# Attention with low-rank embedding, then a routed mixture-of-experts feed-forward

A Trainium2 kernel in raw Bass, and a series of changes to it. Each change is traced through the code, then its result is given.

The kernel runs an attention phase and then a feed-forward phase, each over 16 groups of 512 tokens, with one program per engine and semaphores between them. In the attention phase a turn has 16 steps; `MIDWAY` and `END` list which products the tensor engine places in the `work` banks of PSUM at each step, and the scalar and vector engines read them out. `split_ar` prepares `ar` from gathered rows in `gath` one group ahead, and counts its own steps on `ar_split`. In the feed-forward phase each group has 2 shared and 32 expert units: the tensor engine fills `ps_g` and `ps_u`, the scalar engine squares, the vector engine's `linear` and `weigh` form `t`, and `hidden_hi` and `hidden_lo` split `t` into two float32r parts for the next product. Loops use `Fori` for the middle groups and plain Python calls for the ends, with counts written as multiples of the group number.

## The inputs

The reference program's inputs, by name, type and shape:

~~~text
x: int32 [64, 128]
L0_tok_base_weight: float32 [32000, 512]
L0_tok_lora_A: float32 [16, 32000]
L0_tok_lora_B: float32 [512, 16]
L0_attn_W_dq: float32 [512, 128]
L0_attn_W_uq: float32 [128, 512]
L0_attn_q_ln_g: float32 [128]
L0_attn_q_ln_b: float32 [128]
L0_attn_W_dkv: float32 [512, 128]
L0_attn_W_ukv: float32 [128, 1024]
L0_attn_kv_ln_g: float32 [128]
L0_attn_kv_ln_b: float32 [128]
L0_attn_W_o: float32 [512, 512]
L0_ffn_sw1: float32 [256, 512]
L0_ffn_swg: float32 [256, 512]
L0_ffn_sw2: float32 [512, 256]
L0_ffn_rw1: float32 [16, 256, 128]
L0_ffn_rwg: float32 [16, 256, 128]
L0_ffn_rw2: float32 [16, 128, 256]
L0_ffn_Wg: float32 [16, 512]
L0_ffn_Wdown: float32 [128, 512]
L0_ffn_Wup: float32 [512, 128]
L0_ffn_biases: float32 [16]
~~~

## The kernel

This version passes the check below. Parts that the changes do not touch are left out, as marked.

~~~python
import concourse.bass as bass
from concourse import mybir
from contextlib import ExitStack
F32 = mybir.dt.float32
F32R = mybir.dt.float32r
BF16 = mybir.dt.bfloat16
I32 = mybir.dt.int32
ALU = mybir.AluOpType
ACT = mybir.ActivationFunctionType
AX = mybir.AxisListType
P = 128
D = 512
DC = D // P
VOCAB, RANK = 32000, 16
HEADS = 16
DH = D // HEADS
HPC = P // DH
SEQS = 64
TILES = 4
TOK = TILES * P
GROUPS = SEQS // TILES
EPS = 1e-5
RSQRT_MAGIC = 0x5F3759DF
NEWTON_OPS = 4 + 3 * 4
MASKED = -1e30
W_DQKV = 0
W_UQ = W_DQKV + DC * 256
W_UK = W_UQ + D
W_UV = W_UK + D
W_O = W_UV + D
W_ATTN = W_O + DC * D
W_PIECES = (slice(0, W_UQ), slice(W_UQ, W_O), slice(W_O, W_ATTN))
def at_least(engine, semaphore, value):
    if not (isinstance(value, int) and value <= 0):
        engine.wait_ge(semaphore, value)
def wait_alone(engine, semaphore, value, passed):
    if not (isinstance(value, int) and value <= 0):
        engine.wait_ge(semaphore, value)
        engine.sem_inc(passed, 1)
def rsqrt_seed(dve, step, base, var, v, nhalf, bits, y):
    dve.tensor_scalar(v, var, EPS, None, ALU.add).then_inc(step, 1)
    dve.tensor_scalar(nhalf, var, EPS, -0.5, ALU.add, ALU.mult).then_inc(step, 1)
    dve.wait_ge(step, base + 1)
    dve.tensor_scalar(bits, v.bitcast(I32), 1, None, ALU.logical_shift_right).then_inc(step, 1)
    dve.wait_ge(step, base + 3)
    dve.tensor_scalar(y.bitcast(I32), bits, -1, RSQRT_MAGIC, ALU.mult, ALU.add).then_inc(step, 1)
def rsqrt_steps(pool, step, base, nhalf, t, y, passed, steps=range(3)):
    for k in steps:
        pool.wait_ge(step, base + 4 + 4 * k)
        pool.tensor_tensor(t, nhalf, y, ALU.mult).then_inc(step, 1)
        pool.wait_ge(step, base + 5 + 4 * k)
        pool.tensor_tensor(t, t, y, ALU.mult).then_inc(step, 1)
        wait_alone(pool, step, base + 6 + 4 * k, passed)
        pool.tensor_scalar(t, t, 1.5, None, ALU.add).then_inc(step, 1)
        pool.wait_ge(step, base + 7 + 4 * k)
        pool.tensor_tensor(y, y, t, ALU.mult).then_inc(step, 1)
def shift_of(pool, done, count, mean, y, t, shift, passed):
    pool.tensor_tensor(t, mean, y, ALU.mult).then_inc(done, 1)
    wait_alone(pool, done, 2 * count + 1, passed)
    pool.tensor_scalar(shift, t, -1.0, None, ALU.mult).then_inc(done, 1)
SLOTS = TILES * DC
INV_LAG, NORM_LAG, T_LAG, PV_LAG = 1, 1, 2, 4
MIDWAY = {1: (("art", 1), ("h", 0), ("h", 1)), 2: (("h", 2), ("v", 0)), 3: (("h", 3), ("q", 2)),
          4: (("v", 2),), 5: (("v", 3),), 7: (("out", 0), ("xt", 3)), 8: (("out", 1),),
          9: (("out", 2),), 14: (("k", 0),)}
END = {0: (("k", 1), ("art", 0)), 1: (("q", 1),), 2: (("v", 1),), 3: (("k", 2),),
       5: (("xt", 0), ("xt", 1)), 6: (("xt", 2),), 7: (("wd", 0), ("wd", 1)),
       9: (("q", 3), ("k", 3)), 10: (("out", 3),), 11: (("ct", 0), ("ct", 1)), 15: (("q", 0),)}
FRONT = ("art", "h", "xt", "wd", "ct")
STATS_AT, NORM_AT, C_NORM_AT = (2, 3), 5, 10
O_HI_AT = {11: 0, 14: 1, 0: 2, 4: 3}
O_LO_AT = {11: 0, 15: 1, 1: 2, 4: 3}
GATHER_AT, RSTD_AT, C_RSTD_AT = 5, 4, 9
INVERT_FIRST = (2, 4, 5, 7, 8, 9, 10, 11, 12, 14, 15)
ON_DVE = (("art", 1), ("q", 0), ("v", 1), ("v", 3))
K_ON_DVE = (2, 3, 1, 2)
SOON, LATER = ("k", "h", "ct", "v", "q", "art", "xt", "wd"), ("out",)
DRAINS = 2
def is_turn(n, which):
    return isinstance(n, int) and n == which
def has_part(n, part, i):
    if part == "out":
        return not (is_turn(n, -1) or is_turn(n, 0))
    if part in FRONT or (part in "qk" and i == 0):
        return not (is_turn(n, GROUPS - 1) or is_turn(n, GROUPS))
# ... lines 86 to 102 left out
def attention_phase(nc, table, tok, lora_b, w_attn, ln, h2):
    with ExitStack() as ctx:
        def sb(name, shape, dt):
            return ctx.enter_context(nc.sbuf_tensor(name, shape, dt))
        def pb(name, shape, dt):
            return ctx.enter_context(nc.psum_tensor(name, shape, dt))
        def sem(name):
            return ctx.enter_context(nc.semaphore(name))
# ... lines 111 to 202 left out
        block = ctx.enter_context(nc.Block())
        def full(engine, n, part, i):
            bank, before = place(n, part, i)
            engine.wait_ge(work_full[bank], before + 1)
        def empty(engine, n, part, i):
            bank, before = place(n, part, i)
            at_least(engine, work_free[bank], DRAINS * before)
        def drained(engine, n, part, i):
            bank, before = place(n, part, i)
            engine.wait_ge(work_free[bank], DRAINS * (before + 1))
        def bank_of(n, part, i):
            return work[:, place(n, part, i)[0], :]
        def was_read(instruction, n, part, i, drains=DRAINS):
            instruction.then_inc(work_free[place(n, part, i)[0]], drains)
        def slots_of(n):
            return range(0 if is_turn(n, -1) or is_turn(n, GROUPS) else SLOTS)
        def has_slot(n, slot):
            if slot < 0:
                return not (is_turn(n, -1) or is_turn(n, 0))
            return slot in slots_of(n)
        @block.sync
        def _(sp):
# ... lines 225 to 231 left out
            sp.dma_start(lora_hi[RANK:2 * RANK, :].bitcast(F32),
                         lora_lo[RANK:2 * RANK, :].bitcast(F32)).then_inc(lora_placed, 16)
            def turn(n):
                if has_part(n, "out", 0):
                    for t in range(TILES):
                        bank, before = place(n, "out", t)
                        wait_alone(sp, work_free[bank], DRAINS * (before + 1), sp_passed)
                        sp.dma_start(h2[bass.ds((n - 1) * TOK + t * P, P), :],
                                     res[:, t, :]).then_inc(stored[t], 16)
                if slots_of(n):
                    for t in range(TILES):
                        wait_alone(sp, stored[t], 16 * n, sp_passed)
                        wait_alone(sp, res_kept[t], 16 * (n + 1), sp_passed)
                        sp.dma_start(res[:, t, :], res_next[:, t, :]).then_inc(res_loaded[t], 16)
                if has_part(n, "h", 0):
                    for t in range(TILES):
                        bank, before = place(n, "h", t)
                        wait_alone(sp, work_free[bank], DRAINS * (before + 1), sp_passed)
                        wait_alone(sp, res_loaded[t], 16 * (n + 1), sp_passed)
                        sp.dma_start(res_next[:, t, :], h[:, t, :]).then_inc(res_kept[t], 16)
# ... lines 252 to 289 left out
            def turn(n):
                ahead = has_part(n, "h", 0)
                for step in range(SLOTS):
                    if has_slot(n, step - NORM_LAG):
                        normalise_probs(n, step - NORM_LAG)
                    if step == GATHER_AT and ahead and not is_turn(n, GROUPS - 2):
                        wait_gathered(n + 1)
                        drained(pool, n, "h", TILES - 1)
                        gather(n + 2)
                        if is_turn(n, -1):
                            pool.wait_ge(w_lo_done, len(W_PIECES))
                            pool.memset(k_diag[:, :, :, :, :], 0.0).then_inc(k_zeroed, 1)
                    if step == RSTD_AT and ahead:
                        newton_of(2 * NEWTON_OPS * (n + 1), TILES)
                    if step == C_RSTD_AT and ahead:
                        newton_of(2 * NEWTON_OPS * (n + 1) + NEWTON_OPS, 2 * TILES)
# ... lines 306 to 314 left out
            def split_matmul(out, lhs, rhs, first, last):
                (a_hi, a_lo), (b_hi, b_lo) = lhs, rhs
                pe.matmul(out, a_hi, b_hi, start=first, stop=False)
                pe.matmul(out, a_hi, b_lo, start=False, stop=False)
                return pe.matmul(out, a_lo, b_hi, start=False, stop=last)
            def wts(col, n):
                return w_hi[:, col:col + n], w_lo[:, col:col + n]
# ... lines 322 to 422 left out
            def turn(n):
                for step in range(SLOTS):
                    if step > 0 and has_slot(n, step):
                        scores(n, step)
                    work_on(n, MIDWAY.get(step, ()))
                    if has_slot(n, step - T_LAG):
                        probs_turn(n, step - T_LAG)
                    if has_slot(n, step - PV_LAG):
                        heads_out(n, step - PV_LAG)
                    if step == 0 and has_slot(n, 0):
                        scores(n, 0)
                    work_on(n, END.get(step, ()))
# ... lines 435 to 444 left out
        def _(act):
# ... lines 446 to 487 left out
            def o_hi(n, m):
# ... lines 489 to 491 left out
                act.activation(oT_hi[:, m, :], ps_o[:, m % 2, :], ACT.Copy).then_inc(oT_hi_done, 1)
            def read_work(n, uses):
                for part, i in uses:
                    if part == "ct" and has_part(n, part, i):
                        c_hi(n, i)
                    elif (has_part(n, part, i) and part in ("art", "xt", "wd", "q", "k", "v")
                          and (part, i) not in ON_DVE):
                        full(act, n, part, i)
                        if part == "art":
                            ar_copy(n, i)
                        elif part == "xt":
                            x_hi(n, i)
                        elif part == "wd":
                            c_copy(n, i)
                        elif part == "q":
                            q_copy(n, i)
                        elif part == "k":
                            k_copy(n, i)
                        else:
                            v_copy(n, i)
            def turn(n):
                if not is_turn(n, -1):
                    read_work(n - 1, END[SLOTS - 1])
                for step in range(SLOTS):
                    if step > 0:
                        read_work(n, END.get(step - 1, ()))
                    if step in O_HI_AT and has_slot(n, 0 if O_HI_AT[step] < 2 else -1):
                        o_hi(n, O_HI_AT[step])
                    if has_slot(n, step):
                        exps(n, step)
                    read_work(n, MIDWAY.get(step, ()))
                    if has_slot(n, step - T_LAG):
                        pT_copy(n, step - T_LAG)
            for i, cols in enumerate(W_PIECES):
                act.wait_ge(w_loaded[i], 16)
                act.activation(w_hi[:, cols], raw[:, cols], ACT.Copy).then_inc(w_hi_done, 1)
            act.wait_ge(loaded, 16)
            turn(-1)
# ... lines 530 to 535 left out
        def _(dve):
            def split_ar(g):
                for t in range(TILES):
                    dve.wait_ge(gathered[t], 16 * (g + 1))
                dve.tensor_copy(ar[:, :, 0:RANK], gath[:, :, D:D + RANK]).then_inc(ar_split, 1)
                dve.tensor_copy(ar[:, :, RANK:2 * RANK], gath[:, :, D:D + RANK]).then_inc(ar_split, 1)
                dve.wait_ge(ar_split, 3 * g + 1)
                dve.tensor_tensor(ar[:, :, 2 * RANK:3 * RANK], gath[:, :, D:D + RANK],
                                  ar[:, :, 0:RANK].bitcast(F32), ALU.subtract).then_inc(ar_split, 1)
            def h_add(n, t):
                full(dve, n, "h", t)
# ... lines 547 to 549 left out
            def h_stat(n, t):
                drained(dve, n, "h", t)
                dve.bn_stats(stats[:, t, :], h[:, t, :]).then_inc(h_stats, 1)
# ... lines 553 to 565 left out
            def normalise(g):
                dve.wait_ge(newton, 2 * NEWTON_OPS * g + NEWTON_OPS)
                for t in range(TILES):
                    dve.tensor_scalar(xn[:, t, :], h[:, t, :], moments[:, t, 0:1], nw[:, 4, t:t + 1],
                                      ALU.subtract, ALU.mult).then_inc(xn_done, 1)
            def x_lo(n, t):
                dve.wait_ge(xT_hi_done, TILES * (n + 1) + t + 1)
# ... lines 573 to 584 left out
            def c_norm(n):
                dve.wait_ge(newton, 2 * NEWTON_OPS * (n + 2))
                for a in range(2 * TILES):
                    part = c[:, a // 2, (a % 2) * P:(a % 2 + 1) * P]
                    op = dve.tensor_scalar(part, part, cmoments[:, a, 0:1], nw[:, 4, a:a + 1],
                                           ALU.subtract, ALU.mult)
                op.then_inc(c_done, 1)
            def c_gain(n, j):
# ... lines 593 to 596 left out
                dve.tensor_scalar(cT[:, j, :], bank_of(n, "ct", j), gains[:, 2 * j:2 * j + 1],
                                  gains[:, 2 * j + 1:2 * j + 2], ALU.mult, ALU.add).then_inc(cT_done, 1)
            def c_lo(n, j):
                dve.wait_ge(cT_done, 2 * (n + 1) + 2)
# ... lines 601 to 624 left out
            def row_max(g, s):
                dve.wait_ge(scores_full, SLOTS * g + s + 1)
                dve.tensor_reduce(nmax[:, s % 4, :], ps_s[:, s % 2, :, :], AX.X, ALU.max,
                                  negate=True).then_inc(max_done, 1)
            def invert_total(n, s):
                dve.wait_ge(exp_done, SLOTS * n + s + 1)
                dve.reciprocal(inv[:, s % 4, :], total[:, s % 4, :]).then_inc(inv_done, 1)
            def o_lo(n, m):
                dve.wait_ge(oT_hi_done, DC * (n - (m >= 2)) + m + 1)
                dve.tensor_tensor(oT_lo[:, m, :], ps_o[:, m % 2, :], oT_hi[:, m, :].bitcast(F32),
                                  ALU.subtract).then_inc(oT_lo_done, 1)
            def read_work(n, uses, parts):
                for part, i in uses:
                    if has_part(n, part, i) and part in parts:
                        if part == "k":
                            k_copy(n, i)
                        elif part == "out":
                            add_out(n, i)
                        elif part == "h":
                            h_add(n, i)
                        elif (part, i) in ON_DVE:
                            full(dve, n, part, i)
                            if part == "v":
                                v_copy(n, i)
                            elif part == "q":
                                q_copy(n, i)
                            else:
                                ar_copy(n, i)
                        elif part == "xt":
                            x_lo(n, i)
                        elif part == "wd":
                            c_moment(n, i)
                            if i == 1:
                                c_seed(n + 1)
                        elif part == "ct":
                            c_gain(n, 1 - i)
            def turn(n):
                ahead = has_part(n, "h", 0)
                for step in range(SLOTS):
                    if step in INVERT_FIRST and has_slot(n, step - INV_LAG):
                        invert_total(n, step - INV_LAG)
                    if step > 0:
                        read_work(n, END.get(step - 1, ()), SOON)
                    elif not is_turn(n, -1):
                        read_work(n - 1, END[SLOTS - 1], SOON + LATER)
                    if has_slot(n, step):
                        row_max(n, step)
                    read_work(n, MIDWAY.get(step, ()), SOON + LATER)
                    read_work(n, END.get(step - 1, ()), LATER)
                    if ahead and step == C_NORM_AT:
                        c_norm(n)
                    if step not in INVERT_FIRST and has_slot(n, step - INV_LAG):
                        invert_total(n, step - INV_LAG)
                    if step in O_LO_AT and has_slot(n, 0 if O_LO_AT[step] < 2 else -1):
                        o_lo(n, O_LO_AT[step])
                    if ahead:
                        if step == 0:
                            split_ar(n + 1)
                        if step in STATS_AT:
                            h_stat(n, 2 * STATS_AT.index(step))
                            h_stat(n, 2 * STATS_AT.index(step) + 1)
                        if step == STATS_AT[1]:
                            h_moment(n + 1)
                            h_seed(n + 1)
                        if step == NORM_AT:
                            normalise(n + 1)
                        if ("ct", 0) in END.get(step - 1, ()):
                            c_lo(n, 0)
                            c_lo(n, 1)
            dve.memset(ar[:, :, :].bitcast(F32), 0.0).then_inc(ar_zeroed, 1)
            dve.wait_ge(tok_loaded, 16)
            dve.tensor_scalar(tok_neg[:, :], tok_raw[:, :], 0, VOCAB, ALU.is_lt, ALU.mult).then_inc(tok_step, 1)
            dve.wait_ge(tok_step, 1)
            dve.tensor_tensor(tok_fix[:, :], tok_raw[:, :], tok_neg[:, :], ALU.add).then_inc(tok_step, 1)
# ... lines 699 to 702 left out
            dve.tensor_copy(lora_hi[:, :], lora_raw[:, :]).then_inc(lora_split, 1)
            dve.wait_ge(lora_split, 1)
            dve.tensor_tensor(lora_lo[:, :], lora_raw[:, :], lora_hi[:, :].bitcast(F32),
                              ALU.subtract).then_inc(lora_split, 1)
            dve.wait_ge(ident_done, 2)
            dve.tensor_copy(ident_r[:, :], ident[:, :]).then_inc(ident_conv, 1)
            dve.tensor_copy(ident_b[:, :], ident[:, :]).then_inc(ident_conv, 1)
            for i, cols in enumerate(W_PIECES):
                dve.wait_ge(w_hi_done, i + 1)
                dve.tensor_tensor(w_lo[:, cols], raw[:, cols], w_hi[:, cols].bitcast(F32),
                                  ALU.subtract).then_inc(w_lo_done, 1)
            dve.wait_ge(loaded, 16)
            turn(-1)
            turn(0)
            with dve.Fori(1, GROUPS - 1) as n:
                turn(n)
            turn(GROUPS - 1)
            turn(GROUPS)
LAT, HID, EXPERTS, TOP = 128, 256, 16, 8
HC = HID // P
ROUTE_SCALE = 2.5
TAKEN = -1e30
F_DOWN = 0
F_S1 = F_DOWN + DC * LAT
F_SG = F_S1 + DC * HID
F_S2 = F_SG + DC * HID
F_UP = F_S2 + HC * D
F_EXP = F_UP + D
E_COLS = 2 * HID + HC * LAT
W_FFN = F_EXP + EXPERTS * E_COLS
PIECE = 1024
PIECES = W_FFN // PIECE
EARLY_PIECES = PIECES // 2
V_XT, V_LOGITS, V_XL, V_LT, V_WT, V_OUT = 0, 4, 5, 6, 7, 8
TURN_USES = 12
FIRST_USES = 8
UNITS = 2 * EXPERTS
ALL_UNITS = UNITS + HC
Y_LAG = 3
F_STATS, F_MOMENTS, F_SEED, F_RSTD, F_SHIFT, F_XN, F_XT = (
    (3, 5, 7, 9), 10, 11, (12, 13, 14), 15, (17, 18, 19, 20), (20, 23, 26, 29))
F_SPLIT = range(2, 2 + 2 * (PIECES - EARLY_PIECES), 2)
def ffn_phase(nc, h2, w_ffn, w_gate, biases, w_rows, out):
    with ExitStack() as ctx:
        def sb(name, shape, dt):
            return ctx.enter_context(nc.sbuf_tensor(name, shape, dt))
        def pb(name, shape, dt):
            return ctx.enter_context(nc.psum_tensor(name, shape, dt))
        def sem(name):
            return ctx.enter_context(nc.semaphore(name))
        f_hi = sb("f_hi", [P, W_FFN], F32R)
        f_lo = sb("f_lo", [P, W_FFN], F32R)
# ... lines 755 to 759 left out
        res = sb("fres", [P, TILES, D], F32)
        stats = sb("fstats", [P, TILES, 6], F32)
        moments = sb("fmoments", [P, TILES, 2], F32)
        nw = sb("fnw", [P, 5, TILES], F32)
        shift = sb("shift", [P, TILES], F32)
        xT_hi = sb("fxT_hi", [P, DC, TOK], F32R)
        xT_lo = sb("fxT_lo", [P, DC, TOK], F32R)
        xl_hi = sb("xl_hi", [P, TOK], F32R)
        xl_lo = sb("xl_lo", [P, TOK], F32R)
        sh_hi = sb("sh_hi", [P, HC, TOK], F32R)
        sh_lo = sb("sh_lo", [P, HC, TOK], F32R)
        square = sb("square", [P, 2, TOK], F32)
        t = sb("t", [P, 2, TOK], F32)
        t_hi = sb("t_hi", [P, 2, TOK], F32R)
        t_lo = sb("t_lo", [P, 2, TOK], F32R)
        acc_hi, acc_lo = t_hi[:, 0, :], t_lo[:, 0, :]
        logits = sb("logits", [2 * EXPERTS, TOK], F32)
        route = sb("route", [P, 6, TILES, EXPERTS], F32)
        top = sb("top", [P, TILES, TOP], F32)
        wsum = sb("wsum", [P, 2, TILES], F32)
        weights = sb("weights", [P, TILES, 2 * EXPERTS], F32)
        wT = sb("wT", [EXPERTS, TOK], F32)
        w_all = sb("w_all", [P, 2, TOK], F32)
        ps_g = pb("ps_g", [P, 2, TOK], F32)
        ps_u = pb("ps_u", [P, 2, TOK], F32)
        ps_y = pb("ps_y", [P, TOK], F32)
        work = pb("fwork", [P, 2, 512], F32)
        s_piece = [sem(f"piece{i}") for i in range(PIECES)]
        piece_hi = sem("piece_hi")
        piece_lo = sem("piece_lo")
        small_loaded = sem("small_loaded")
        f_zeroed = sem("f_zeroed")
        f_ident = sem("f_ident")
        small_step = sem("small_step")
        x_loaded = sem("x_loaded")
        fres_loaded = sem("fres_loaded")
        work_full = [sem(f"fwork_full{b}") for b in range(2)]
# ... lines 797 to 819 left out
        acc_hi_done = sem("acc_hi_done")
        acc_lo_done = sem("acc_lo_done")
        out_stored = sem("out_stored")
        dve_passed = sem("fdve_passed")
        sp_passed = sem("fsp_passed")
        pe_passed = sem("fpe_passed")
        ROUTE_OPS = 2 + 2 * TILES + 5
        block = ctx.enter_context(nc.Block())
        def piece(weights, i):
            return weights[:, i * PIECE:(i + 1) * PIECE]
        def staged(i):
            if i in (2, 3):
                return (square, t)[i - 2][:, :, :].rearrange("p b k -> p (b k)")
            return res[:, :, :].rearrange("p t d -> p (t d)")[:, (i % 2) * PIECE:(i % 2 + 1) * PIECE]
        def full(engine, half, k):
            engine.wait_ge(work_full[k % 2], half + k // 2 + 1)
        def empty(engine, half, k):
            at_least(engine, work_free[k % 2], half + k // 2)
        def drained(engine, half, k):
            engine.wait_ge(work_free[k % 2], half + k // 2 + 1)
        def front_half(g):
            if isinstance(g, int) and g == 0:
                return 0
            return (TURN_USES // 2) * (g - 1) + FIRST_USES // 2
        def out_half(g):
            return (TURN_USES // 2) * g + FIRST_USES // 2
        def out_use(g):
            return 0 if isinstance(g, int) and g == GROUPS - 1 else V_OUT
        @block.sync
        def _(sp):
# ... lines 850 to 867 left out
            def load_piece(i):
                if i >= 4:
                    sp.wait_ge(piece_lo, 1 + (i - 4 if i < 6 else i - 2))
                sp.dma_start(staged(i), piece(w_ffn, i)).then_inc(s_piece[i], 16)
            def store_rows(g):
                wait_drained(front_half(g), V_WT)
                sp.dma_start(w_rows[bass.ds(g * EXPERTS, EXPERTS), :], wT[:, :]).then_inc(rows_stored, 16)
            def spread(g, e):
                if e == 0:
                    wait_alone(sp, rows_stored, 16 * (g + 1), sp_passed)
                wait_alone(sp, t_done, UNITS * g + HC * (e - 1), sp_passed)
                sp.dma_start(w_all[:, e % 2, :], w_rows[bass.ds(g * EXPERTS + e, 1), :].to_broadcast(
                    [P, TOK])).then_inc(w_spread[e % 2], 16)
# ... lines 881 to 886 left out
            def group(g, more):
                if more:
                    load_x(g + 1, g)
                first = isinstance(g, int) and g == 0
                if not first:
                    load_res(g)
                for e in range(2, EXPERTS):
                    spread(g, e)
                    if first and EARLY_PIECES + e < PIECES:
                        load_piece(EARLY_PIECES + e)
                if first:
                    sp.wait_ge(piece_lo, PIECES)
                    load_res(g)
                if more:
                    store_rows(g + 1)
                    spread(g + 1, 0)
                    spread(g + 1, 1)
                store(g)
            group(0, True)
            with sp.Fori(1, GROUPS - 1) as g:
                group(g, True)
            group(GROUPS - 1, False)
            sp.wait_ge(out_stored, 16 * TILES * GROUPS)
        @block.gpsimd
        def _(pool):
            pool.memset(fident[:, :], 0.0).then_inc(f_ident, 1)
            pool.wait_ge(f_ident, 1)
            pool.affine_select(out=fident[:, :], in_=fident[:, :], compare_op=ALU.not_equal, fill=1.0,
                               base=0, pattern=[[-1, P]], channel_multiplier=1).then_inc(f_ident, 1)
            def hidden_lo(g, j):
                pool.wait_ge(t_hi_done, ALL_UNITS * g + j + 1)
                lo, hi = (sh_lo[:, j, :], sh_hi[:, j, :]) if j < HC else (t_lo[:, j % 2, :], t_hi[:, j % 2, :])
                pool.tensor_tensor(lo, t[:, j % 2, :], hi.bitcast(F32), ALU.subtract).then_inc(t_lo_done, 1)
            def group(g):
                for j in range(ALL_UNITS):
                    hidden_lo(g, j)
            group(0)
            with pool.Fori(1, GROUPS) as g:
                group(g)
        @block.tensor
        def _(pe):
            def split_matmul(o, lhs, rhs, first, last):
                (a_hi, a_lo), (b_hi, b_lo) = lhs, rhs
                pe.matmul(o, a_hi, b_hi, start=first, stop=False)
                pe.matmul(o, a_hi, b_lo, start=False, stop=False)
                return pe.matmul(o, a_lo, b_hi, start=False, stop=last)
            def wts(col, n):
                return f_hi[:, col:col + n], f_lo[:, col:col + n]
            def xs(m):
                return xT_hi[:, m, :], xT_lo[:, m, :]
            def x_turn(g, half, i):
# ... lines 938 to 963 left out
                                      logits[:, i * P:(i + 1) * P], fident[0:2 * EXPERTS, 0:2 * EXPERTS])
                mm.then_inc(work_full[V_LT % 2], 1)
            def weights_turn(g, half):
                k = V_WT
                pe.wait_ge(route_step, ROUTE_OPS * (g + 1))
                empty(pe, half, k)
                for i in range(TILES):
                    mm = pe.transpose(work[0:2 * EXPERTS, k % 2, i * P:(i + 1) * P], weights[:, i, :],
                                      fident[:, :])
                mm.then_inc(work_full[k % 2], 1)
            def shared(g, j):
                n = ALL_UNITS * g + j
                for bank, col, sem_free, sem_full in ((ps_g, F_SG, relu_done, g_full),
                                                      (ps_u, F_S1, t1_done, u_full)):
                    at_least(pe, sem_free, n - 1)
                    for m in range(DC):
                        mm = split_matmul(bank[:, j % 2, :], wts(col + m * HID + j * P, P), xs(m),
                                          m == 0, m == DC - 1)
                    mm.then_inc(sem_full, 1)
            def first_products(g, n):
                e, j = divmod(n, HC)
                b = (HC + n) % 2
                for bank, col, sem_free, sem_full in ((ps_g, HID, relu_done, g_full),
                                                      (ps_u, 0, t1_done, u_full)):
                    pe.wait_ge(sem_free, ALL_UNITS * g + HC + n - 1)
                    split_matmul(bank[:, b, :], wts(F_EXP + e * E_COLS + col + j * P, P),
                                 (xl_hi[:, :], xl_lo[:, :]), True, True).then_inc(sem_full, 1)
            def second_product(g, n):
                e, j = divmod(n, HC)
                if n == 0:
                    at_least(pe, acc_lo_done, g)
                pe.wait_ge(t_lo_done, ALL_UNITS * g + HC + n + 1)
                b = n % 2
                split_matmul(ps_y[:, :], wts(F_EXP + e * E_COLS + 2 * HID + j * LAT, LAT),
                             (t_hi[:, b, :], t_lo[:, b, :]), n == 0, n == UNITS - 1).then_inc(y_done, 1)
            def output(g, half, i):
                k = out_use(g) + i
                empty(pe, half, k)
                if i == 0:
# ... lines 1003 to 1007 left out
                split_matmul(work[:, k % 2, :], (acc_hi[:, i * P:(i + 1) * P], acc_lo[:, i * P:(i + 1) * P]),
                             wts(F_UP, D), False, True).then_inc(work_full[k % 2], 1)
            def group(g, more):
                half = front_half(g + 1)
                for n in range(UNITS + Y_LAG):
                    if n < UNITS:
                        if n == 0:
                            drained(pe, front_half(g), V_XL)
                        if isinstance(g, int) and g == 0:
                            pe.wait_ge(piece_lo, piece_of(F_EXP + (n // HC + 1) * E_COLS))
                        first_products(g, n)
                    if more:
                        if n in F_XT:
                            x_turn(g + 1, half, F_XT.index(n))
                        if n == UNITS:
                            route_logits(g + 1, half)
                        if n == UNITS + 1:
                            to_latent(g + 1, half)
                    if n >= Y_LAG:
                        second_product(g, n - Y_LAG)
                if more:
                    logits_turn(g + 1, half)
                    shared(g + 1, 0)
                    shared(g + 1, 1)
                    weights_turn(g + 1, half)
                for i in range(TILES):
                    output(g, out_half(g), i)
            def piece_of(col):
                return -(-col // PIECE)
            pe.wait_ge(f_ident, 2)
# ... lines 1038 to 1040 left out
            route_logits(0, 0)
            pe.wait_ge(piece_lo, piece_of(F_S1))
            to_latent(0, 0)
            logits_turn(0, 0)
            pe.wait_ge(piece_lo, piece_of(F_EXP))
            shared(0, 0)
            shared(0, 1)
# ... lines 1048 to 1053 left out
        def _(act):
# ... lines 1055 to 1058 left out
            def x_hi(g, half, i):
                full(act, half, V_XT + i)
                act.activation(xT_hi[:, :, i * P:(i + 1) * P],
                               work[:, i % 2, :].rearrange("p (m k) -> p m k", m=DC),
                               ACT.Copy).then_inc(xT_hi_done, 1)
            def logits_copy(g, half):
                full(act, half, V_LOGITS)
                act.activation(logits[:, :], work[0:2 * EXPERTS, V_LOGITS % 2, :],
                               ACT.Copy).then_inc(work_free[V_LOGITS % 2], 1)
            def latent_hi(g, half):
                full(act, half, V_XL)
                act.activation(xl_hi[:, :], work[:, V_XL % 2, :], ACT.Copy).then_inc(xl_hi_done, 1)
            def logits_back(g, half):
                full(act, half, V_LT)
                act.activation(weights[:, :, :],
                               work[:, V_LT % 2, 0:TILES * 2 * EXPERTS].rearrange("p (t e) -> p t e", t=TILES),
                               ACT.Copy).then_inc(work_free[V_LT % 2], 1)
            def sigmoid(g):
                act.wait_ge(route_step, ROUTE_OPS * g + 1)
                act.activation(route[:, 1, :, :], route[:, 0, :, :], ACT.Sigmoid).then_inc(sig_done, 1)
            def weights_copy(g, half):
                k = V_WT
                full(act, half, k)
                act.activation(wT[:, :], work[0:EXPERTS, k % 2, :], ACT.Copy).then_inc(work_free[k % 2], 1)
            def squares(g, j):
                n = ALL_UNITS * g + j
                act.wait_ge(g_full, n + 1)
                at_least(act, t1_done, n - 1)
                act.activation(square[:, j % 2, :], ps_g[:, j % 2, :], ACT.Relu).then_inc(relu_done, 1)
            def squares_end(g, j):
                act.wait_ge(relu_done, ALL_UNITS * g + j + 1)
                act.activation(square[:, j % 2, :], square[:, j % 2, :], ACT.Square).then_inc(square_done, 1)
            def hidden_hi(g, j):
                n = ALL_UNITS * g + j
                if j < HC:
                    if not (isinstance(g, int) and g == 0):
                        full(act, out_half(g - 1), out_use(g - 1) + TILES - 1)
                    act.wait_ge(t1_done, n + 1)
                    dst = sh_hi[:, j, :]
                else:
                    act.wait_ge(t_done, UNITS * g + j - HC + 1)
                    at_least(act, y_done, UNITS * g + j - HC - 1)
                    dst = t_hi[:, j % 2, :]
                act.activation(dst, t[:, j % 2, :], ACT.Copy).then_inc(t_hi_done, 1)
            def sum_hi(g):
                act.wait_ge(y_done, UNITS * (g + 1))
                act.activation(acc_hi, ps_y[:, :], ACT.Copy).then_inc(acc_hi_done, 1)
            def split(i):
                act.wait_ge(s_piece[i], 16)
                act.activation(piece(f_hi, i), staged(i), ACT.Copy).then_inc(piece_hi, 1)
            def group(g, more):
                half = front_half(g + 1)
                for n in range(UNITS):
                    squares(g, HC + n)
                    squares_end(g, HC + n)
                    hidden_hi(g, HC + n - 1)
                    if isinstance(g, int) and g == 0 and n in F_SPLIT:
                        split(EARLY_PIECES + F_SPLIT.index(n))
                    if more and n in F_XN:
                        normalise(g + 1, F_XN.index(n))
                    if more and n in F_XT:
                        x_hi(g + 1, half, F_XT.index(n))
                hidden_hi(g, HC + UNITS - 1)
                if more:
                    logits_copy(g + 1, half)
                    latent_hi(g + 1, half)
                sum_hi(g)
                if more:
                    logits_back(g + 1, half)
                    sigmoid(g + 1)
                    squares(g + 1, 0)
                    squares_end(g + 1, 0)
                    squares(g + 1, 1)
                    squares_end(g + 1, 1)
                    weights_copy(g + 1, half)
                    hidden_hi(g + 1, 0)
# ... lines 1135 to 1161 left out
        def _(dve):
# ... lines 1163 to 1182 left out
            def x_lo(g, half, i):
                dve.wait_ge(xT_hi_done, TILES * g + i + 1)
                dve.tensor_tensor(xT_lo[:, :, i * P:(i + 1) * P],
                                  work[:, i % 2, :].rearrange("p (m k) -> p m k", m=DC),
                                  xT_hi[:, :, i * P:(i + 1) * P].bitcast(F32),
                                  ALU.subtract).then_inc(work_free[i % 2], 1)
            def latent_lo(g, half):
                dve.wait_ge(xl_hi_done, g + 1)
                dve.tensor_tensor(xl_lo[:, :], work[:, V_XL % 2, :], xl_hi[:, :].bitcast(F32),
                                  ALU.subtract).then_inc(work_free[V_XL % 2], 1)
            def routing(g, half):
                base = ROUTE_OPS * g
# ... lines 1195 to 1218 left out
                done(13)
                did(dve.reciprocal(wsum[:, 1, :], wsum[:, 0, :]))
                done(14)
                did(dve.scalar_tensor_tensor(out=weights[:, :, 0:EXPERTS], in0=r[5], scalar=ROUTE_SCALE,
                                             in1=wsum[:, 1, :].rearrange("p (t o) -> p t o", o=1)
                                             .to_broadcast([P, TILES, EXPERTS]),
                                             op0=ALU.mult, op1=ALU.mult))
                assert count[0] == ROUTE_OPS
            def linear(g, j):
                n = ALL_UNITS * g + j
                dve.wait_ge(square_done, n + 1)
                dve.wait_ge(u_full, n + 1)
                at_least(dve, t_lo_done, n - 1)
                dve.tensor_tensor(t[:, j % 2, :], ps_u[:, j % 2, :], square[:, j % 2, :],
                                  ALU.mult).then_inc(t1_done, 1)
            def weigh(g, j):
                dve.wait_ge(t1_done, ALL_UNITS * g + j + 1)
                e = (j - HC) // HC
                dve.wait_ge(w_spread[e % 2], 16 * ((EXPERTS // 2) * g + e // 2 + 1))
                dve.tensor_tensor(t[:, j % 2, :], t[:, j % 2, :], w_all[:, e % 2, :], ALU.mult).then_inc(t_done, 1)
            def sum_lo(g):
                dve.wait_ge(acc_hi_done, g + 1)
                dve.tensor_tensor(acc_lo, ps_y[:, :], acc_hi.bitcast(F32),
                                  ALU.subtract).then_inc(acc_lo_done, 1)
            def add_out(g, i):
                k = out_use(g) + i
                full(dve, out_half(g), k)
                if i == 0:
                    dve.wait_ge(fres_loaded, 16 * (g + 1))
                dve.tensor_tensor(res[:, i, :], res[:, i, :], work[:, k % 2, :],
                                  ALU.add).then_inc(work_free[k % 2], 1)
            def split(i):
                dve.wait_ge(piece_hi, i + 1)
                dve.tensor_tensor(piece(f_lo, i), staged(i), piece(f_hi, i).bitcast(F32),
                                  ALU.subtract).then_inc(piece_lo, 1)
            def group(g, more):
                half = front_half(g + 1)
                for n in range(UNITS):
                    linear(g, HC + n)
                    weigh(g, HC + n)
                    if isinstance(g, int) and g == 0 and n in F_SPLIT:
                        split(EARLY_PIECES + F_SPLIT.index(n))
                    if more:
                        if n in F_STATS:
                            x_moments_of(g + 1, F_STATS.index(n))
                        if n == F_MOMENTS:
                            x_moments_of(g + 1, TILES)
                        if n == F_SEED:
                            x_seed(g + 1)
                        if n in F_RSTD:
                            x_rstd(g + 1, F_RSTD.index(n))
                        if n == F_SHIFT:
                            x_shift(g + 1)
                        if n in F_XT:
                            x_lo(g + 1, half, F_XT.index(n))
                if more:
                    latent_lo(g + 1, half)
                sum_lo(g)
                if more:
                    routing(g + 1, half)
                    linear(g + 1, 0)
                    linear(g + 1, 1)
                for i in range(TILES):
                    add_out(g, i)
# ... lines 1283 to 1287 left out
            dve.tensor_tensor(gate[:, :, EXPERTS:2 * EXPERTS], gate_raw[:, :, :],
                              gate[:, :, 0:EXPERTS].bitcast(F32), ALU.subtract).then_inc(small_step, 1)
            for part in range(TILES + 1):
                x_moments_of(0, part)
# ... lines 1292 to 1313 left out
_F = "L0_ffn_"
_A = "L0_attn_"
def _chunks(w):
    return w.reshape(w.shape[0] // P, P, w.shape[1]).transpose(1, 0, 2).reshape(P, -1)
def build(nc, table, tok, lora_b, w_attn, ln, w_ffn, w_gate, biases, out):
    h2 = nc.dram_tensor("h2", [GROUPS * TOK, D], F32, kind="Internal").ap()
    attention_phase(nc, table, tok, lora_b, w_attn, ln, h2)
    w_rows = nc.dram_tensor("w_rows", [GROUPS * EXPERTS, TOK], F32, kind="Internal").ap()
    ffn_phase(nc, h2, w_ffn, w_gate, biases, w_rows, out)
def kernel(**inputs):
# ... lines 1324 to 1346 left out
    for name, array in laid_out.items():
        array = np.ascontiguousarray(array)
        arrays["in_" + name] = array
        args.append(nc.dram_tensor("in_" + name, array.shape, mybir.dt.from_np(array.dtype),
                                   kind="ExternalInput").ap())
    out = nc.dram_tensor("out_0", (SEQS * P, D), F32, kind="ExternalOutput").ap()
# ... lines 1353 to 1356 left out
~~~

## The check

Each version is built for the chip and then run in the instruction-level simulator with its race detector on. The run must end, and the outputs must be finite and agree with the reference within bounds. A version can fail by a data race (a PSUM bank conflict among them), a semaphore race, a deadlock, NaN or inf, wrong values, a read of memory that it has not written, or a refusal by the build. The simulator fills memory that was never written with NaN and refuses most reads of bytes that still belong to an earlier tile.

## Change 1, to the kernel above

~~~diff
--- before.py
+++ after.py
@@ -739,6 +739,8 @@
 UNITS = 2 * EXPERTS
 ALL_UNITS = UNITS + HC
 Y_LAG = 3
+T_SLOTS = 4
+U_BANKS = 3
 F_STATS, F_MOMENTS, F_SEED, F_RSTD, F_SHIFT, F_XN, F_XT = (
     (3, 5, 7, 9), 10, 11, (12, 13, 14), 15, (17, 18, 19, 20), (20, 23, 26, 29))
 F_SPLIT = range(2, 2 + 2 * (PIECES - EARLY_PIECES), 2)
@@ -769,7 +771,7 @@
         sh_hi = sb("sh_hi", [P, HC, TOK], F32R)
         sh_lo = sb("sh_lo", [P, HC, TOK], F32R)
         square = sb("square", [P, 2, TOK], F32)
-        t = sb("t", [P, 2, TOK], F32)
+        t = sb("t", [P, T_SLOTS, TOK], F32)
         t_hi = sb("t_hi", [P, 2, TOK], F32R)
         t_lo = sb("t_lo", [P, 2, TOK], F32R)
         acc_hi, acc_lo = t_hi[:, 0, :], t_lo[:, 0, :]
@@ -781,7 +783,7 @@
         wT = sb("wT", [EXPERTS, TOK], F32)
         w_all = sb("w_all", [P, 2, TOK], F32)
         ps_g = pb("ps_g", [P, 2, TOK], F32)
-        ps_u = pb("ps_u", [P, 2, TOK], F32)
+        ps_u = pb("ps_u", [P, U_BANKS, TOK], F32)
         ps_y = pb("ps_y", [P, TOK], F32)
         work = pb("fwork", [P, 2, 512], F32)
         s_piece = [sem(f"piece{i}") for i in range(PIECES)]
@@ -829,8 +831,33 @@
             return weights[:, i * PIECE:(i + 1) * PIECE]
         def staged(i):
             if i in (2, 3):
-                return (square, t)[i - 2][:, :, :].rearrange("p b k -> p (b k)")
+                return (square, t)[i - 2][:, 0:2, :].rearrange("p b k -> p (b k)")
             return res[:, :, :].rearrange("p t d -> p (t d)")[:, (i % 2) * PIECE:(i % 2 + 1) * PIECE]
+        def t_slot(j):
+            return 2 + j if j < HC else (j - HC) % T_SLOTS
+        def t_slot_left(g, j):
+            if j < HC:
+                return ALL_UNITS * (g - 1) + HC + UNITS - 2 + j + 1
+            n = j - HC
+            if n < 2:
+                return ALL_UNITS * (g - 1) + HC + UNITS - T_SLOTS + n + 1
+            if n < T_SLOTS:
+                return ALL_UNITS * g + n - 2 + 1
+            return ALL_UNITS * g + HC + n - T_SLOTS + 1
+        def u_bank(j):
+            return 1 - j if j < HC else (j - HC + 1) % U_BANKS
+        def u_left(engine, g, j):
+            n = j - HC
+            if n < 0:
+                at_least(engine, t_done, UNITS * (g - 1) + UNITS - 2 - j + 1)
+            elif n == 0:
+                engine.wait_ge(t1_done, ALL_UNITS * g + 1)
+            elif n == 1:
+                at_least(engine, t_done, UNITS * g)
+            elif n == 2:
+                engine.wait_ge(t1_done, ALL_UNITS * g + 2)
+            else:
+                engine.wait_ge(t_done, UNITS * g + n - U_BANKS + 1)
         def full(engine, half, k):
             engine.wait_ge(work_full[k % 2], half + k // 2 + 1)
         def empty(engine, half, k):
@@ -973,21 +1000,25 @@
                 mm.then_inc(work_full[k % 2], 1)
             def shared(g, j):
                 n = ALL_UNITS * g + j
-                for bank, col, sem_free, sem_full in ((ps_g, F_SG, relu_done, g_full),
-                                                      (ps_u, F_S1, t1_done, u_full)):
-                    at_least(pe, sem_free, n - 1)
-                    for m in range(DC):
-                        mm = split_matmul(bank[:, j % 2, :], wts(col + m * HID + j * P, P), xs(m),
-                                          m == 0, m == DC - 1)
-                    mm.then_inc(sem_full, 1)
+                at_least(pe, relu_done, n - 1)
+                for m in range(DC):
+                    mm = split_matmul(ps_g[:, j % 2, :], wts(F_SG + m * HID + j * P, P), xs(m),
+                                      m == 0, m == DC - 1)
+                mm.then_inc(g_full, 1)
+                u_left(pe, g, j)
+                for m in range(DC):
+                    mm = split_matmul(ps_u[:, u_bank(j), :], wts(F_S1 + m * HID + j * P, P), xs(m),
+                                      m == 0, m == DC - 1)
+                mm.then_inc(u_full, 1)
             def first_products(g, n):
                 e, j = divmod(n, HC)
-                b = (HC + n) % 2
-                for bank, col, sem_free, sem_full in ((ps_g, HID, relu_done, g_full),
-                                                      (ps_u, 0, t1_done, u_full)):
-                    pe.wait_ge(sem_free, ALL_UNITS * g + HC + n - 1)
-                    split_matmul(bank[:, b, :], wts(F_EXP + e * E_COLS + col + j * P, P),
-                                 (xl_hi[:, :], xl_lo[:, :]), True, True).then_inc(sem_full, 1)
+                xl = xl_hi[:, :], xl_lo[:, :]
+                pe.wait_ge(relu_done, ALL_UNITS * g + HC + n - 1)
+                split_matmul(ps_g[:, (HC + n) % 2, :], wts(F_EXP + e * E_COLS + HID + j * P, P),
+                             xl, True, True).then_inc(g_full, 1)
+                u_left(pe, g, HC + n)
+                split_matmul(ps_u[:, u_bank(HC + n), :], wts(F_EXP + e * E_COLS + j * P, P),
+                             xl, True, True).then_inc(u_full, 1)
             def second_product(g, n):
                 e, j = divmod(n, HC)
                 if n == 0:
@@ -1228,14 +1259,20 @@
                 n = ALL_UNITS * g + j
                 dve.wait_ge(square_done, n + 1)
                 dve.wait_ge(u_full, n + 1)
-                at_least(dve, t_lo_done, n - 1)
-                dve.tensor_tensor(t[:, j % 2, :], ps_u[:, j % 2, :], square[:, j % 2, :],
-                                  ALU.mult).then_inc(t1_done, 1)
+                product = ps_u[:, u_bank(j), :]
+                if j < HC:
+                    at_least(dve, t_lo_done, t_slot_left(g, j))
+                    dst = t[:, t_slot(j), :]
+                else:
+                    dst = product
+                dve.tensor_tensor(dst, product, square[:, j % 2, :], ALU.mult).then_inc(t1_done, 1)
             def weigh(g, j):
                 dve.wait_ge(t1_done, ALL_UNITS * g + j + 1)
                 e = (j - HC) // HC
                 dve.wait_ge(w_spread[e % 2], 16 * ((EXPERTS // 2) * g + e // 2 + 1))
-                dve.tensor_tensor(t[:, j % 2, :], t[:, j % 2, :], w_all[:, e % 2, :], ALU.mult).then_inc(t_done, 1)
+                at_least(dve, t_lo_done, t_slot_left(g, j))
+                dve.tensor_tensor(t[:, t_slot(j), :], ps_u[:, u_bank(j), :], w_all[:, e % 2, :],
+                                  ALU.mult).then_inc(t_done, 1)
             def sum_lo(g):
                 dve.wait_ge(acc_hi_done, g + 1)
                 dve.tensor_tensor(acc_lo, ps_y[:, :], acc_hi.bitcast(F32),
~~~

The change gives `t` four slots and `ps_u` three banks, and makes `linear` write expert products in place in `ps_u`, from which `weigh` fills `t`. Two things are to be checked: whether each bank of `ps_u` is refilled only after the wait in `u_left` covers its last reader, and whether `hidden_hi` and `hidden_lo` read the slot of `t` written for their unit.

`u_bank` gives shared units 0 and 1 banks 1 and 0, and expert unit n bank (n + 1) % 3. Unit 0 refills bank 1 at `t1_done` 34g + 1, unit 1 refills bank 2 at `t_done` 32g, and unit 2 refills bank 0 at `t1_done` 34g + 2. From unit 3 on, `t_done` 32g + n - 2 is the `weigh` of unit n - 3. Shared units wait for units 30 and 29 of the group before. Each count covers its bank's last reader.

`linear` puts shared unit 0 in slot `t_slot(0)` = 2, but `hidden_lo` reads `t[:, j % 2, :]`, slot 0. In group 0 the `weigh` of expert unit 0 writes slot 0, and `t_slot_left` gives -34 + 2 + 32 - 4 + 0 + 1 = -3, which `at_least` drops. Its other waits, on `t1_done` and `w_spread`, say nothing of GpSimd. The write can overtake that read of `t`: a data race.

A second fault is in the values: shared unit 0's halves come from slot 0, not from its product. Only the final comparison would show that.

Verdict: it fails with a data race.

Result: the version failed with a data race.

~~~text
RaceCondition: Single-core race (core 0)
WRITE(t) without proper synchronization with prior op READ(t) which is Pool instruction #733, but this WRITE is only synchronized with Pool instructions through #732.
Prior Instruction I-4302 :  PL TensorTensor wait:S[t_hi_done]>=1 out=[dt.float32r@sh_lo_set:[[1024, 128], [1, 512]]] in=[dt.float32@t_set:[[2048, 128], [1, 512]], dt.float32@sh_hi_set:[[1024, 128], [1, 512]]] op=AluOpType.subtract  update:S[t_lo_done]++1
Current Instruction I-7598 : DVE TensorTensor wait:S[w_spread0]>=16 out=[dt.float32@t_set:[[2048, 128], [1, 512]]] in=[dt.float32@ps_u_set+512:[[1536, 128], [1, 512]], dt.float32@w_all_set:[[1024, 128], [1, 512]]] op=AluOpType.mult  update:S[t_done]++1
~~~

## Change 2, to the kernel above

This one passes the check and is taken as given; a later change starts from it.

~~~diff
--- before.py
+++ after.py
@@ -60,17 +60,17 @@
     pool.tensor_scalar(shift, t, -1.0, None, ALU.mult).then_inc(done, 1)
 SLOTS = TILES * DC
 INV_LAG, NORM_LAG, T_LAG, PV_LAG = 1, 1, 2, 4
-MIDWAY = {1: (("art", 1), ("h", 0), ("h", 1)), 2: (("h", 2), ("v", 0)), 3: (("h", 3), ("q", 2)),
-          4: (("v", 2),), 5: (("v", 3),), 7: (("out", 0), ("xt", 3)), 8: (("out", 1),),
-          9: (("out", 2),), 14: (("k", 0),)}
-END = {0: (("k", 1), ("art", 0)), 1: (("q", 1),), 2: (("v", 1),), 3: (("k", 2),),
-       5: (("xt", 0), ("xt", 1)), 6: (("xt", 2),), 7: (("wd", 0), ("wd", 1)),
-       9: (("q", 3), ("k", 3)), 10: (("out", 3),), 11: (("ct", 0), ("ct", 1)), 15: (("q", 0),)}
+MIDWAY = {0: (("art", 0), ("art", 1)), 1: (("h", 1),), 2: (("v", 0), ("h", 3)), 3: (("q", 2),),
+          4: (("v", 2),), 5: (("v", 3),), 6: (("xt", 0), ("xt", 1)), 7: (("out", 1),),
+          9: (("out", 2),), 10: (("k", 3),), 14: (("k", 0),)}
+END = {0: (("k", 1), ("h", 0)), 1: (("q", 1), ("h", 2)), 2: (("v", 1),), 3: (("k", 2),),
+       5: (("out", 0),), 6: (("xt", 2), ("xt", 3)), 7: (("wd", 0),), 8: (("wd", 1),),
+       9: (("q", 3),), 10: (("out", 3),), 12: (("ct", 0), ("ct", 1)), 15: (("q", 0),)}
 FRONT = ("art", "h", "xt", "wd", "ct")
-STATS_AT, NORM_AT, C_NORM_AT = (2, 3), 5, 10
+STATS_AT, NORM_AT, C_NORM_AT, SPLIT_AT = (1, 2), 4, 11, 12
 O_HI_AT = {11: 0, 14: 1, 0: 2, 4: 3}
 O_LO_AT = {11: 0, 15: 1, 1: 2, 4: 3}
-GATHER_AT, RSTD_AT, C_RSTD_AT = 5, 4, 9
+GATHER_AT, RSTD_AT, C_RSTD_AT = 4, 3, 10
 INVERT_FIRST = (2, 4, 5, 7, 8, 9, 10, 11, 12, 14, 15)
 ON_DVE = (("art", 1), ("q", 0), ("v", 1), ("v", 3))
 K_ON_DVE = (2, 3, 1, 2)
@@ -669,8 +669,8 @@
                         read_work(n - 1, END[SLOTS - 1], SOON + LATER)
                     if has_slot(n, step):
                         row_max(n, step)
+                    read_work(n, END.get(step - 1, ()), LATER)
                     read_work(n, MIDWAY.get(step, ()), SOON + LATER)
-                    read_work(n, END.get(step - 1, ()), LATER)
                     if ahead and step == C_NORM_AT:
                         c_norm(n)
                     if step not in INVERT_FIRST and has_slot(n, step - INV_LAG):
@@ -678,8 +678,8 @@
                     if step in O_LO_AT and has_slot(n, 0 if O_LO_AT[step] < 2 else -1):
                         o_lo(n, O_LO_AT[step])
                     if ahead:
-                        if step == 0:
-                            split_ar(n + 1)
+                        if step == SPLIT_AT and not is_turn(n, GROUPS - 2):
+                            split_ar(n + 2)
                         if step in STATS_AT:
                             h_stat(n, 2 * STATS_AT.index(step))
                             h_stat(n, 2 * STATS_AT.index(step) + 1)
@@ -712,12 +712,13 @@
                 dve.tensor_tensor(w_lo[:, cols], raw[:, cols], w_hi[:, cols].bitcast(F32),
                                   ALU.subtract).then_inc(w_lo_done, 1)
             dve.wait_ge(loaded, 16)
+            split_ar(0)
             turn(-1)
             turn(0)
-            with dve.Fori(1, GROUPS - 1) as n:
+            with dve.Fori(1, GROUPS - 2) as n:
                 turn(n)
-            turn(GROUPS - 1)
-            turn(GROUPS)
+            for n in range(GROUPS - 2, GROUPS + 1):
+                turn(n)
 LAT, HID, EXPERTS, TOP = 128, 256, 16, 8
 HC = HID // P
 ROUTE_SCALE = 2.5
~~~

## Change 3, to the kernel above

This one passes the check and is taken as given; a later change starts from it.

~~~diff
--- before.py
+++ after.py
@@ -739,6 +739,8 @@
 UNITS = 2 * EXPERTS
 ALL_UNITS = UNITS + HC
 Y_LAG = 3
+T_SLOTS = 4
+U_BANKS = 3
 F_STATS, F_MOMENTS, F_SEED, F_RSTD, F_SHIFT, F_XN, F_XT = (
     (3, 5, 7, 9), 10, 11, (12, 13, 14), 15, (17, 18, 19, 20), (20, 23, 26, 29))
 F_SPLIT = range(2, 2 + 2 * (PIECES - EARLY_PIECES), 2)
@@ -769,7 +771,7 @@
         sh_hi = sb("sh_hi", [P, HC, TOK], F32R)
         sh_lo = sb("sh_lo", [P, HC, TOK], F32R)
         square = sb("square", [P, 2, TOK], F32)
-        t = sb("t", [P, 2, TOK], F32)
+        t = sb("t", [P, T_SLOTS, TOK], F32)
         t_hi = sb("t_hi", [P, 2, TOK], F32R)
         t_lo = sb("t_lo", [P, 2, TOK], F32R)
         acc_hi, acc_lo = t_hi[:, 0, :], t_lo[:, 0, :]
@@ -781,7 +783,7 @@
         wT = sb("wT", [EXPERTS, TOK], F32)
         w_all = sb("w_all", [P, 2, TOK], F32)
         ps_g = pb("ps_g", [P, 2, TOK], F32)
-        ps_u = pb("ps_u", [P, 2, TOK], F32)
+        ps_u = pb("ps_u", [P, U_BANKS, TOK], F32)
         ps_y = pb("ps_y", [P, TOK], F32)
         work = pb("fwork", [P, 2, 512], F32)
         s_piece = [sem(f"piece{i}") for i in range(PIECES)]
@@ -829,8 +831,33 @@
             return weights[:, i * PIECE:(i + 1) * PIECE]
         def staged(i):
             if i in (2, 3):
-                return (square, t)[i - 2][:, :, :].rearrange("p b k -> p (b k)")
+                return (square, t)[i - 2][:, 0:2, :].rearrange("p b k -> p (b k)")
             return res[:, :, :].rearrange("p t d -> p (t d)")[:, (i % 2) * PIECE:(i % 2 + 1) * PIECE]
+        def t_slot(j):
+            return 2 + j if j < HC else (j - HC) % T_SLOTS
+        def t_slot_left(g, j):
+            if j < HC:
+                return ALL_UNITS * (g - 1) + HC + UNITS - 2 + j + 1
+            n = j - HC
+            if n < 2:
+                return ALL_UNITS * (g - 1) + HC + UNITS - T_SLOTS + n + 1
+            if n < T_SLOTS:
+                return ALL_UNITS * g + n - 2 + 1
+            return ALL_UNITS * g + HC + n - T_SLOTS + 1
+        def u_bank(j):
+            return 1 - j if j < HC else (j - HC + 1) % U_BANKS
+        def u_left(engine, g, j):
+            n = j - HC
+            if n < 0:
+                at_least(engine, t_done, UNITS * (g - 1) + UNITS - 2 - j + 1)
+            elif n == 0:
+                engine.wait_ge(t1_done, ALL_UNITS * g + 1)
+            elif n == 1:
+                at_least(engine, t_done, UNITS * g)
+            elif n == 2:
+                engine.wait_ge(t1_done, ALL_UNITS * g + 2)
+            else:
+                engine.wait_ge(t_done, UNITS * g + n - U_BANKS + 1)
         def full(engine, half, k):
             engine.wait_ge(work_full[k % 2], half + k // 2 + 1)
         def empty(engine, half, k):
@@ -916,7 +943,7 @@
             def hidden_lo(g, j):
                 pool.wait_ge(t_hi_done, ALL_UNITS * g + j + 1)
                 lo, hi = (sh_lo[:, j, :], sh_hi[:, j, :]) if j < HC else (t_lo[:, j % 2, :], t_hi[:, j % 2, :])
-                pool.tensor_tensor(lo, t[:, j % 2, :], hi.bitcast(F32), ALU.subtract).then_inc(t_lo_done, 1)
+                pool.tensor_tensor(lo, t[:, t_slot(j), :], hi.bitcast(F32), ALU.subtract).then_inc(t_lo_done, 1)
             def group(g):
                 for j in range(ALL_UNITS):
                     hidden_lo(g, j)
@@ -973,21 +1000,25 @@
                 mm.then_inc(work_full[k % 2], 1)
             def shared(g, j):
                 n = ALL_UNITS * g + j
-                for bank, col, sem_free, sem_full in ((ps_g, F_SG, relu_done, g_full),
-                                                      (ps_u, F_S1, t1_done, u_full)):
-                    at_least(pe, sem_free, n - 1)
-                    for m in range(DC):
-                        mm = split_matmul(bank[:, j % 2, :], wts(col + m * HID + j * P, P), xs(m),
-                                          m == 0, m == DC - 1)
-                    mm.then_inc(sem_full, 1)
+                at_least(pe, relu_done, n - 1)
+                for m in range(DC):
+                    mm = split_matmul(ps_g[:, j % 2, :], wts(F_SG + m * HID + j * P, P), xs(m),
+                                      m == 0, m == DC - 1)
+                mm.then_inc(g_full, 1)
+                u_left(pe, g, j)
+                for m in range(DC):
+                    mm = split_matmul(ps_u[:, u_bank(j), :], wts(F_S1 + m * HID + j * P, P), xs(m),
+                                      m == 0, m == DC - 1)
+                mm.then_inc(u_full, 1)
             def first_products(g, n):
                 e, j = divmod(n, HC)
-                b = (HC + n) % 2
-                for bank, col, sem_free, sem_full in ((ps_g, HID, relu_done, g_full),
-                                                      (ps_u, 0, t1_done, u_full)):
-                    pe.wait_ge(sem_free, ALL_UNITS * g + HC + n - 1)
-                    split_matmul(bank[:, b, :], wts(F_EXP + e * E_COLS + col + j * P, P),
-                                 (xl_hi[:, :], xl_lo[:, :]), True, True).then_inc(sem_full, 1)
+                xl = xl_hi[:, :], xl_lo[:, :]
+                pe.wait_ge(relu_done, ALL_UNITS * g + HC + n - 1)
+                split_matmul(ps_g[:, (HC + n) % 2, :], wts(F_EXP + e * E_COLS + HID + j * P, P),
+                             xl, True, True).then_inc(g_full, 1)
+                u_left(pe, g, HC + n)
+                split_matmul(ps_u[:, u_bank(HC + n), :], wts(F_EXP + e * E_COLS + j * P, P),
+                             xl, True, True).then_inc(u_full, 1)
             def second_product(g, n):
                 e, j = divmod(n, HC)
                 if n == 0:
@@ -1228,14 +1259,20 @@
                 n = ALL_UNITS * g + j
                 dve.wait_ge(square_done, n + 1)
                 dve.wait_ge(u_full, n + 1)
-                at_least(dve, t_lo_done, n - 1)
-                dve.tensor_tensor(t[:, j % 2, :], ps_u[:, j % 2, :], square[:, j % 2, :],
-                                  ALU.mult).then_inc(t1_done, 1)
+                product = ps_u[:, u_bank(j), :]
+                if j < HC:
+                    at_least(dve, t_lo_done, t_slot_left(g, j))
+                    dst = t[:, t_slot(j), :]
+                else:
+                    dst = product
+                dve.tensor_tensor(dst, product, square[:, j % 2, :], ALU.mult).then_inc(t1_done, 1)
             def weigh(g, j):
                 dve.wait_ge(t1_done, ALL_UNITS * g + j + 1)
                 e = (j - HC) // HC
                 dve.wait_ge(w_spread[e % 2], 16 * ((EXPERTS // 2) * g + e // 2 + 1))
-                dve.tensor_tensor(t[:, j % 2, :], t[:, j % 2, :], w_all[:, e % 2, :], ALU.mult).then_inc(t_done, 1)
+                at_least(dve, t_lo_done, t_slot_left(g, j))
+                dve.tensor_tensor(t[:, t_slot(j), :], ps_u[:, u_bank(j), :], w_all[:, e % 2, :],
+                                  ALU.mult).then_inc(t_done, 1)
             def sum_lo(g):
                 dve.wait_ge(acc_hi_done, g + 1)
                 dve.tensor_tensor(acc_lo, ps_y[:, :], acc_hi.bitcast(F32),
~~~

## Change 4, on top of change 3

~~~diff
--- before.py
+++ after.py
@@ -1130,7 +1130,7 @@
                     act.wait_ge(t_done, UNITS * g + j - HC + 1)
                     at_least(act, y_done, UNITS * g + j - HC - 1)
                     dst = t_hi[:, j % 2, :]
-                act.activation(dst, t[:, j % 2, :], ACT.Copy).then_inc(t_hi_done, 1)
+                act.activation(dst, t[:, t_slot(j), :], ACT.Copy).then_inc(t_hi_done, 1)
             def sum_hi(g):
                 act.wait_ge(y_done, UNITS * (g + 1))
                 act.activation(acc_hi, ps_y[:, :], ACT.Copy).then_inc(acc_hi_done, 1)
~~~

The change makes `hidden_hi` read `t` at `t_slot(j)` instead of `j % 2`. Two things are to be checked: whether `hidden_hi` reads, for shared and expert units alike, the slot that `linear` or `weigh` filled and `hidden_lo` reads, and whether the `t_lo_done` counts from `t_slot_left` keep each slot of `t` from being rewritten before both reads end.

`linear` writes shared unit j to `t[:, t_slot(j), :]`, slot 2 or 3, and raises `t1_done`. `weigh` writes expert unit n to slot n % 4 and raises `t_done`. `hidden_hi` reads `t[:, t_slot(j), :]` after `t1_done` 34g + j + 1 or `t_done` 32g + n + 1, the increments of those same writes. `hidden_lo` reads the same slot after `t_hi_done` 34g + j + 1, so both halves split one unit's value.

Because `hidden_lo` waits for its unit's `hidden_hi`, a count on `t_lo_done` covers both reads. Shared units take slots 2 and 3 from units 30 and 31 of the group before: 34(g - 1) + 33 and + 34. Expert units 0 and 1 take slots 0 and 1 from units 28 and 29: + 31 and + 32. Units 2 and 3 follow the shared units: 34g + 1 and 34g + 2. Later units follow n - 4: 34g + n - 1. `t_slot_left` returns each of these.

In group 0 slots 0 and 1 held staged piece 3, and `pe.wait_ge(piece_lo, piece_of(F_EXP))` asks for 4 split pieces before `shared(0, 0)`.

Verdict: it passes the check.

Result: the version passed the check.

## Change 5, on top of change 2

~~~diff
--- before.py
+++ after.py
@@ -678,8 +678,8 @@
                     if step in O_LO_AT and has_slot(n, 0 if O_LO_AT[step] < 2 else -1):
                         o_lo(n, O_LO_AT[step])
                     if ahead:
-                        if step == SPLIT_AT and not is_turn(n, GROUPS - 2):
-                            split_ar(n + 2)
+                        if step == 0:
+                            split_ar(n + 1)
                         if step in STATS_AT:
                             h_stat(n, 2 * STATS_AT.index(step))
                             h_stat(n, 2 * STATS_AT.index(step) + 1)
~~~

The change moves the `split_ar` call inside `turn` from step 12, for group `n + 2`, to step 0, for group `n + 1`. Two things are to be checked: whether the calls of `split_ar` raise `ar_split` by the counts its waits assume for each group, and whether `ar` holds the right group's rows when the `art` transposes scheduled at step 0 read it.

The call `split_ar(0)` before `turn(-1)` stays, and at step 0 of turn -1 `split_ar(n + 1)` is `split_ar(0)` again. The first call leaves `ar_split` at 3. The second call's two copies are increments 4 and 5, but its `dve.wait_ge(ar_split, 3 * g + 1)` asks for 1, reached in the first call. Its subtract then reads `ar[:, :, 0:RANK]` with no wait covering the copy that has just been issued into those columns. That is a data race on `ar`. At this spot a chip would not be harmed: the bytes are group 0's both times, and the Trainium skill's VectorE page says that one intervening vector operation removes the stale read; the second copy stands between.

The order at step 0 is a second fault. `read_work(n, MIDWAY.get(step, ()), SOON + LATER)` waits for `art` 1 before `split_ar(n + 1)` is issued. In turn 0 the transposes are thus awaited while `ar` still holds group 0's rows instead of group 1's. That is one turn later, so the race in turn -1 is met first.

Verdict: it fails with a data race.

Result: the version failed with a data race.

~~~text
RaceCondition: Single-core race (core 0)
READ(ar) without proper synchronization with prior op WRITE(ar) which is DVE instruction #16, but this READ is only synchronized with DVE instructions through #14.
Prior Instruction I-3025 : DVE TensorCopy wait:S[gathered3]>=16 out=[dt.float32r@ar_set:[[512, 128], [128, 4], [1, 16]]] in=[dt.float32@gath_set+512:[[2112, 128], [528, 4], [1, 16]]]  update:S[ar_split]++1
Current Instruction I-3028 : DVE TensorTensor wait:S[ar_split]>=1 out=[dt.float32r@ar_set+32:[[512, 128], [128, 4], [1, 16]]] in=[dt.float32@gath_set+512:[[2112, 128], [528, 4], [1, 16]], dt.float32@ar_set:[[512, 128], [128, 4], [1, 16]]] op=AluOpType.subtract  update:S[ar_split]++1
~~~

## Change 6, to the kernel above

~~~diff
--- before.py
+++ after.py
@@ -712,12 +712,13 @@
                 dve.tensor_tensor(w_lo[:, cols], raw[:, cols], w_hi[:, cols].bitcast(F32),
                                   ALU.subtract).then_inc(w_lo_done, 1)
             dve.wait_ge(loaded, 16)
+            split_ar(0)
             turn(-1)
             turn(0)
-            with dve.Fori(1, GROUPS - 1) as n:
+            with dve.Fori(1, GROUPS - 2) as n:
                 turn(n)
-            turn(GROUPS - 1)
-            turn(GROUPS)
+            for n in range(GROUPS - 2, GROUPS + 1):
+                turn(n)
 LAT, HID, EXPERTS, TOP = 128, 256, 16, 8
 HC = HID // P
 ROUTE_SCALE = 2.5
~~~

The change adds a `split_ar(0)` call before `turn(-1)` on the vector engine and takes turn `GROUPS - 2` out of its `Fori` loop into a Python loop. Two things are to be checked: whether turns `GROUPS - 2` to `GROUPS` keep the semaphore counts that other engines expect, and whether `ar_split` rises by exactly what the waits on it assume for each group.

`Fori(1, GROUPS - 2)` runs n = 1 to 13, and the Python loop runs 14, 15 and 16. With `turn(-1)` and `turn(0)` every turn still runs once, in order. `has_part` and `slots_of` test n against -1, 0, 15 and 16, so 14 gets the work it had in the loop.

`turn(-1)` reaches step 0 with no slots and no `MIDWAY` entry, and calls `split_ar(n + 1)`, which is `split_ar(0)` a second time. The first call ended in a subtract that reads `ar[:, :, 0:RANK]`. Its only `ar_split` wait, for 1, covered the first copy. The second call waits for `gathered[t]` at 16, already reached, and its first copy writes those same columns with no wait on the subtract: a data race on `ar`. A chip is not harmed here, because the copy stores group 0's same bytes.

A second fault follows. `ar_split` now runs 3 ahead, so the wait for `3 * g + 1` is met before the call's own first copy, starting with this second call's subtract. That subtract comes after the racing copy.

Verdict: it fails with a data race.

Result: the version failed with a data race.

~~~text
RaceCondition: Single-core race (core 0)
WRITE(ar) without proper synchronization with prior op READ(ar) which is DVE instruction #14, but this WRITE is only synchronized with DVE instructions through #12.
Prior Instruction I-3016 : DVE TensorTensor wait:S[ar_split]>=1 out=[dt.float32r@ar_set+32:[[512, 128], [128, 4], [1, 16]]] in=[dt.float32@gath_set+512:[[2112, 128], [528, 4], [1, 16]], dt.float32@ar_set:[[512, 128], [128, 4], [1, 16]]] op=AluOpType.subtract  update:S[ar_split]++1
Current Instruction I-3021 : DVE TensorCopy wait:S[gathered3]>=16 out=[dt.float32r@ar_set:[[512, 128], [128, 4], [1, 16]]] in=[dt.float32@gath_set+512:[[2112, 128], [528, 4], [1, 16]]]  update:S[ar_split]++1
~~~
